# A change to a kernel

A Trainium2 kernel in raw Bass. Each change is traced through the code before it is run; then its result is given, and at the end why.

## The inputs

The reference program's inputs, by name, type and shape:

~~~text
L0_attn_a_x: float32 [4, 256, 512]
L0_attn_a_w_qkv: float32 [768, 512]
L0_attn_a_b_qkv: float32 [768]
L0_attn_a_w_o: float32 [512, 512]
L0_attn_a_b_o: float32 [512]
L0_attn_b_norm_w: float32 [512]
L0_attn_b_in_proj_w: float32 [18560, 512]
L0_attn_b_conv_w: float32 [10240, 4]
L0_attn_b_conv_b: float32 [10240]
L0_attn_b_dt_bias: float32 [128]
L0_attn_b_A_log: float32 [128]
L0_attn_b_Dp: float32 [128]
L0_attn_b_gnorm_w: float32 [8192]
L0_attn_b_out_proj_w: float32 [512, 8192]
L0_ffn_W_gate: float32 [1376, 512]
L0_ffn_W_up: float32 [1376, 512]
L0_ffn_W_down: float32 [512, 1376]
L1_attn_b_Wq: float32 [512, 512]
L1_attn_b_Wk: float32 [512, 512]
L1_attn_b_Wv: float32 [512, 512]
L1_attn_b_Wo: float32 [512, 512]
L1_ffn_gate_q: int32 [1376, 512]
L1_ffn_gate_scale: float32 [1376]
L1_ffn_gate_A: float32 [512, 32]
L1_ffn_gate_B: float32 [32, 1376]
L1_ffn_up_q: int32 [1376, 512]
L1_ffn_up_scale: float32 [1376]
L1_ffn_up_A: float32 [512, 32]
L1_ffn_up_B: float32 [32, 1376]
L1_ffn_down_q: int32 [512, 1376]
L1_ffn_down_scale: float32 [512]
L1_ffn_down_A: float32 [1376, 32]
L1_ffn_down_B: float32 [32, 512]
~~~

## The kernel

This version passes the check below. Parts that the changes do not touch are left out, as marked.

~~~python
from contextlib import ExitStack
import numpy as np
import concourse.bass as bass
from concourse import mybir
F32 = mybir.dt.float32
F32R = mybir.dt.float32r
BF16 = mybir.dt.bfloat16
I32 = mybir.dt.int32
ALU = mybir.AluOpType
ACT = mybir.ActivationFunctionType
AX = mybir.AxisListType
P = 128
BATCH, SEQ, D = 4, 256, 512
TOK = BATCH * SEQ
NT = TOK // P
KD = D // P
BT = SEQ // P
HALF = 512
# ... lines 19 to 26 left out
MH, MP, MG, MN, TAPS = 128, 64, 8, 128, 4
D_INNER = MH * MP
GF = D_INNER // MG
GM = GF // P
GH = MH // MG
STEPS = 2 * GM
NCOL = (GM + 2) * (TAPS + 1) + 2 * GM
# ... lines 34 to 36 left out
class Core:
    def __init__(self, nc, ctx):
# ... lines 39 to 45 left out
        sem = lambda name: ctx.enter_context(nc.semaphore(name))
# ... lines 47 to 83 left out
def norm_phase(nc, core, name, add=False, rms_col=None, whole=None):
# ... lines 85 to 87 left out
    with ExitStack() as ctx:
# ... lines 89 to 100 left out
        def evac(eng, half, f):
            out = high[:, f, half * HALF:(half + 1) * HALF]
            src = ps[:, half, f, :]
            if eng is nc.scalar:
                return eng.activation(out, src, ACT.Copy, scale=1.0 if wcol is None else wcol[:, f:f + 1])
# ... lines 106 to 108 left out
        def low_part(half, f):
            tok = slice(half * HALF, (half + 1) * HALF)
            src, hi, out = ps[:, half, f, :], core.xh[:, f, tok], core.xl[:, f, tok]
            if wcol is None:
                nc.vector.tensor_tensor(out, src, hi, ALU.subtract)
            else:
                nc.vector.scalar_tensor_tensor(out=out, in0=src, scalar=wcol[:, f:f + 1], in1=hi, op0=ALU.mult,
                                               op1=ALU.subtract)
# ... lines 117 to 121 left out
        def _(dve):
# ... lines 123 to 126 left out
            with dve.Fori(0, NT) as t:
                dve.bn_stats(st[:, t, :], core.x[:, t, :]).then_inc(s["stats"], 1)
            dve.wait_ge(s["stats"], NT * (run + 1))
            dve.tensor_tensor(DIFF, st[:, :, 1], st[:, :, 4], ALU.subtract)
# ... lines 131 to 144 left out
            for t in range(NT):
                ins = dve.tensor_scalar(xn[:, t, :], core.x[:, t, :], MEAN[:, t:t + 1], RSTD[:, t:t + 1],
                                        ALU.subtract, ALU.mult)
# ... lines 148 to 190 left out
    core.ln_links = links[0]
    core.ln_std += n_std
def slice_steps(eng, half, body):
    for f in range(2):
        body(f, FT * half + f, (half * FT + f) % 2)
    with eng.Fori(0, (FT - 2) // 2) as i:
# ... lines 197 to 204 left out
def ffn_phase(nc, core, name, w_gu, w_down):
    LAST = 2 * FT
    with ExitStack() as ctx:
# ... lines 208 to 221 left out
        (gu_high, gu_low, d_high, d_low, gate_ready, up_ready, silu_done, h_ready, h_high, h_low, down_done,
         acc_added) = (sem(n) for n in ("gu_high", "gu_low", "d_high", "d_low", "gate_ready", "up_ready", "silu_done",
# ... lines 224 to 237 left out
        def _(pe):
            for half in range(2):
                tok = slice(half * HALF, (half + 1) * HALF)
                def gate_up(step, slot):
                    pe.wait_ge(gu_low, step + 1)
                    for w, ready, used in ((0, gate_ready, silu_done), (1, up_ready, h_ready)):
# ... lines 244 to 249 left out
                def down(step, slot, first, last):
                    pe.wait_ge(d_low, step + 1)
                    if first and half:
                        pe.wait_ge(acc_added, 4)
                    pe.wait_ge(h_high, step + 1)
                    for t in range(4):
                        hi = hT_h[:, slot, t * P:(t + 1) * P]
                        pe.matmul(acc[:, t, :], hi, wd_h[:, slot, :], start=first, stop=False, skip_group_check=True)
# ... lines 258 to 270 left out
        def _(act):
            def silu_and_round(step, slot):
                act.wait_ge(gate_ready, step + 1)
# ... lines 274 to 277 left out
                act.activation(hT_h[:, slot, :], hT[:, slot, :], ACT.Copy).then_inc(h_high, 1)
            def work(f, step, slot):
# ... lines 280 to 282 left out
                act.activation(wgu_h[:, slot], wgu[:, slot], ACT.Copy).then_inc(gu_high, 1)
# ... lines 284 to 288 left out
                act.activation(wd_h[:, slot], wd[:, slot], ACT.Copy).then_inc(d_high, 1)
# ... lines 290 to 293 left out
        def _(pool):
            def rests(f, step, slot):
                pool.wait_ge(gu_high, step + 1)
                pool.tensor_tensor(wgu_l[:, slot], wgu[:, slot], wgu_h[:, slot], ALU.subtract).then_inc(gu_low, 1)
                pool.wait_ge(d_high, step + 1)
                pool.tensor_tensor(wd_l[:, slot], wd[:, slot], wd_h[:, slot], ALU.subtract).then_inc(d_low, 1)
# ... lines 300 to 302 left out
        def _(dve):
            def product(step, slot):
# ... lines 305 to 310 left out
                dve.tensor_tensor(hT_l[:, slot, :], hT[:, slot, :], hT_h[:, slot, :],
                                  ALU.subtract).then_inc(h_low, 1)
# ... lines 313 to 318 left out
def quant_ffn_phase(nc, core, name, w_gu, w_down, small):
    LAST = 2 * FT
    with ExitStack() as ctx:
# ... lines 322 to 340 left out
        gate = sb("gate", [P, HALF])
# ... lines 342 to 353 left out
        (small_loaded, scaled, lowx_ready, lowx_kept, gu_ready, d_ready, b_copied, gate_ready, up_ready,
         low_ready, low_kept, gate_kept, up_kept, silu_done, h_ready, h_high, h_low, down_done, lowh_kept, acc_scaled, rank_ready,
         x_added, acc_added) = (
            sem(n) for n in ("small_loaded", "scaled", "lowx_ready", "lowx_kept", "gu_ready",
                             "d_ready", "b_copied", "gate_ready", "up_ready", "low_ready", "low_kept", "gate_kept", "up_kept", "silu_done",
# ... lines 359 to 377 left out
        def _(pe):
# ... lines 379 to 390 left out
            for half in range(2):
# ... lines 392 to 403 left out
                def down(step, slot, first, last):
                    pe.wait_ge(d_ready, step + 1)
                    pe.wait_ge(h_ready, step + 1)
                    if first and half:
                        pe.wait_ge(acc_added, 4)
                    pe.matmul(ps_lowh[0:RANK, :], da_slot[:, slot, :], hT[:, slot, :], start=first, stop=last,
                              skip_group_check=True)
                    pe.wait_ge(h_high, step + 1)
                    for t in range(4):
                        pe.matmul(acc[:, t, :], hT_h[:, slot, t * P:(t + 1) * P], cd[:, slot, :], start=first,
# ... lines 414 to 419 left out
                def both(f, step, slot):
                    pe.wait_ge(gu_ready, step + 1)
                    pe.wait_ge(b_copied, step + 1)
                    codes_and_low(0, step, slot, gate_ready, gate_kept)
# ... lines 424 to 434 left out
        def _(act):
            for n in range(4):
                half, w = n // 2, n % 2
                act.wait_ge(lowx_ready, n + 1)
                act.activation(lowx[:, w, half * HALF:(half + 1) * HALF], (ps_low, ps_lowh)[w][0:RANK, :], ACT.Copy,
                               scale=LR_SCALE).then_inc(lowx_kept, 1)
            def copy_b(f, slot):
                act.activation(b_slot[:, slot, :, :], low_b[:, :, bass.ts(f, P)], ACT.Copy).then_inc(b_copied, 1)
            def keep_low(w, step):
# ... lines 444 to 446 left out
                act.activation(low[:, w, :], ps_low[:], ACT.Copy).then_inc(low_kept, 1)
            def round_h(step, slot):
                act.wait_ge(h_ready, step + 1)
                act.activation(hT_h[:, slot, :], hT[:, slot, :], ACT.Copy).then_inc(h_high, 1)
            def work(f, step, slot):
# ... lines 452 to 460 left out
                act.activation(sil[:], gate[:], ACT.Silu).then_inc(silu_done, 1)
# ... lines 462 to 467 left out
            def keep_lowh(half):
                act.wait_ge(down_done, FT * (half + 1))
                act.activation(lowh[:], ps_lowh[0:RANK, :], ACT.Copy, scale=LR_SCALE).then_inc(lowh_kept, 1)
# ... lines 471 to 476 left out
        def _(pool):
            pool.tensor_tensor(whole_x[:, :, HALF:], core.xh[:, :, HALF:], core.xl[:, :, HALF:],
                               ALU.add).then_inc(whole_ready[1], 1)
            def hidden(step, slot):
# ... lines 481 to 486 left out
                pool.tensor_tensor(hT_l[:, slot, :], hT[:, slot, :], hT_h[:, slot, :],
                                   ALU.subtract).then_inc(h_low, 1)
# ... lines 489 to 491 left out
        def _(dve):
# ... lines 493 to 503 left out
            def keep_gate(f, step):
                dve.wait_ge(gate_ready, step + 1)
                if not early(step, 1):
                    dve.wait_ge(silu_done, step)
                scale_and_add(0, f, step, gate).then_inc(gate_kept, 1)
# ... lines 509 to 545 left out
def across_batch_phase(nc, core, xT):
    B2 = BATCH * BATCH
    with ExitStack() as ctx:
# ... lines 549 to 563 left out
        def _(dve):
# ... lines 565 to 581 left out
            dve.tensor_tensor(ex[:], rows, mx[:].unsqueeze(2).broadcast_to((P, KD * BATCH, BATCH)),
                              ALU.subtract).then_inc(max_done, 1)
# ... lines 584 to 611 left out
def attention_phase(nc, core, name, w_qkv, w_o, kv_heads, causal, b_qkv=None, b_o=None):
# ... lines 613 to 626 left out
    with ExitStack() as ctx:
# ... lines 628 to 656 left out
        (w_loaded, xb_ready, piece_ready, piece_kept, v_ready, rotated, roped_ready, turned, qT_ready, k_dve, k_act,
         scores_ready, max_ready, probs_ready, pT_ready, pT_kept, pv_done, rec_ready, o_ready, oT_ready, oT_kept,
         out_ready, x_added, biased, tri_made) = (
            sem(n) for n in ("w_loaded", "xb_ready", "piece_ready", "piece_kept", "v_ready", "rotated",
# ... lines 661 to 668 left out
        def batches(eng, body):
            with eng.Fori(0, BATCH - 1) as b:
                body(b, False)
            body(BATCH - 1, True)
        def first(bn):
# ... lines 674 to 680 left out
        def _(sp):
            sp.dma_start(wq[:], w_qkv).then_inc(w_loaded, 16)
            sp.dma_start(wo[:], w_o).then_inc(w_loaded, 16)
            if bq is not None:
                sp.dma_start(bq[:], b_qkv.partition_broadcast(P)).then_inc(w_loaded, 16)
                sp.dma_start(bo[:], b_o.partition_broadcast(P)).then_inc(w_loaded, 16)
        @block.tensor
        def _(pe):
            def project(bn, i):
                t, at, width = pieces[i]
                if i == 0:
                    pe.wait_ge(xb_ready, bn + 1)
                    if not first(bn):
# ... lines 694 to 701 left out
            def turn(bn):
                pe.wait_ge(roped_ready, 2 * bn + 2)
                if not first(bn):
# ... lines 705 to 725 left out
            pe.wait_ge(w_loaded, 16 * n_small)
# ... lines 727 to 791 left out
        def _(dve):
            def keep_piece(bn, i):
                t, at, width = pieces[i]
                dve.wait_ge(piece_ready, N_PIECES * bn + i + 1)
                if i == 0 and not first(bn):
# ... lines 797 to 824 left out
            dve.wait_ge(w_loaded, 16 * n_small)
# ... lines 826 to 861 left out
        def _(pool):
            pool.sem_inc(x_added, X0)
            pool.wait_ge(w_loaded, 16 * n_small)
            def prepare(bn):
                if not first(bn):
# ... lines 867 to 869 left out
                if first(bn) and bo is not None:
# ... lines 871 to 873 left out
                for t in range(BT):
                    pool.wait_ge(piece_kept, N_PIECES * bn + N_PIECES // BT * (t + 1))
                    if t or not first(bn):
# ... lines 877 to 891 left out
            with pool.Fori(1, BATCH) as bn:
                prepare(bn)
        @block.scalar
        def _(act):
            def keep_piece(bn, i):
                t, at, width = pieces[i]
                act.wait_ge(piece_ready, N_PIECES * bn + i + 1)
                act.activation(raw[:, t, at:at + width], ps_x[:, 0:width], ACT.Copy).then_inc(piece_kept, 1)
            def keep_queries(bn):
                act.wait_ge(turned, 2 * bn + 1)
                act.activation(qT[:], ps_qT, ACT.Copy, scale=1.0 / float(HD) ** 0.5).then_inc(qT_ready, 1)
            def mask_keys_and_keep_values(bn):
                act.wait_ge(turned, 2 * bn + 2)
                act.activation(v[:], raw[:, :, D + KW:], ACT.Copy).then_inc(v_ready, 1)
                if kv_t > BANKS_K:
                    for g in range(HPT):
                        ins = act.activation(kT[:, BANKS_K:, g, :], ps_kT[:, BANKS_K:kv_t, :], ACT.Copy,
                                             scale=core.consts[:, C_HM + g:C_HM + g + 1])
                    ins.then_inc(k_act, 1)
            def keep_sums(b, t):
                act.wait_ge(oT_ready, 2 * b + t + 1)
                act.activation(oT[:], ps_x[:, :].rearrange("p (c q) -> p c q", q=P), ACT.Copy).then_inc(oT_kept, 1)
# ... lines 914 to 940 left out
def dt_phase(nc, core, mem, dram):
    with ExitStack() as ctx:
# ... lines 943 to 945 left out
        w_h, w_l = (sb(n, [P, KD, MH], F32R) for n in ("w_h", "w_l"))
# ... lines 947 to 953 left out
        expd, w_high, w_low = (sem(n) for n in ("expd", "w_high", "w_low"))
        block = ctx.enter_context(nc.Block())
        @block.sync
        def _(sp):
            sp.dma_start(w[:], dram["m_wdt"]).then_inc(loaded, 16)
            sp.dma_start(col[:, 0:1], dram["m_dtb"]).then_inc(loaded, 16)
            sp.dma_start(col[:, 1:2], dram["m_alog"]).then_inc(loaded, 16)
            sp.dma_start(mem.cols[:], dram["m_cols"]).then_inc(loaded, 16)
            sp.wait_ge(loaded, 64)
        @block.tensor
        def _(pe):
            pe.wait_ge(w_low, 1)
            for half in range(2):
                tok = slice(half * HALF, (half + 1) * HALF)
                for k in range(KD):
                    ins = split_product(pe, ps[:, half, :], w_h[:, k, :], w_l[:, k, :], core.xh[:, k, tok],
# ... lines 970 to 976 left out
        def _(act):
            act.wait_ge(loaded, 64)
            act.activation(w_h[:], w[:], ACT.Copy).then_inc(w_high, 1)
# ... lines 980 to 987 left out
        def _(dve):
# ... lines 989 to 993 left out
            dve.wait_ge(w_high, 1)
            dve.tensor_tensor(w_l[:], w[:], w_h[:], ALU.subtract).then_inc(w_low, 1)
# ... lines 996 to 1007 left out
            dve.tensor_tensor(mem.dec_l[:], dec[:], mem.dec_h[:], ALU.subtract)
            link(dve.memset(mem.start[:], 0.0))
            for b in range(2):
                dve.tensor_copy(mem.start[:, b * SEQ:b * SEQ + P], core.ident)
            dve.memset(mem.ones[:], 1.0)
            dve.wait_ge(turned, 1)
            dve.tensor_copy(mem.dt[:], ps_t[:])
def mix_phase(nc, core, mem, dram):
    with ExitStack() as ctx:
        sb = lambda n, shape, dt=F32: ctx.enter_context(nc.sbuf_tensor("mx_" + n, shape, dt))
        pb = lambda n, shape: ctx.enter_context(nc.psum_tensor("mx_" + n, shape, F32))
        sem = phase_semaphores(nc, ctx, "mx_")
        w = sb("w", [P, 2, 2, KD, P])
        w_h, w_l = (sb(n, [P, 2, 2, KD, P], F32R) for n in ("w_h", "w_l"))
        wout_h, wout_l = (sb(n, [P, GM, D], F32R) for n in ("wout_h", "wout_l"))
        yw_h, yw_l = (sb(n, [P, 2, 2, P], F32R) for n in ("yw_h", "yw_l"))
        cols = sb("cols", [P, NCOL])
        sel = sb("sel", [P, 2, 2, P], F32R)
        cacc = sb("cacc", [P, 2, HALF])
        G = sb("G", [P, BATCH, SEQ + P])
        hidT = sb("hidT", [P, 2, HALF])
        gateT = sb("gateT", [P, 2, HALF])
        hid = sb("hid", [P, 2, 4, P])
        L = sb("L", [P, 2, 2 * SEQ + 2 * P])
        M = sb("M", [P, 2, 2, 2 * SEQ + 2 * P])
        yg = sb("yg", [P, 2, HALF])
        yw = sb("yw", [P, GM, TOK])
        sqsum = sb("sqsum", [P, TOK])
        rms = sb("rms", [P, 3, NT])
        ps_hid = [pb(f"ps_hid{i}", [P, HALF]) for i in range(2)]
        ps_gate, ps_turn, ps_y, ps_misc = (pb(n, [P, HALF]) for n in ("ps_gate", "ps_turn", "ps_y", "ps_misc"))
        ps_dec = [pb(f"ps_dec{i}", [P, HALF]) for i in range(2)]
        flat_M = M[:, :, :, :].rearrange("p a b n -> p (a b n)")
        bT, cT = flat_M[:, 0:TOK], flat_M[:, TOK:2 * TOK]
        w_loaded = [sem(f"w_loaded{i}") for i in range(2)]
        AHEAD = {"conv_done": 2, "scanned": 2, "m_ready": 2, "gate_kept": 1, "gate_ready": 3, "values_kept": 1,
                 "y2_done": 2, "yg_done": 2, "yw_done": 2, "sq_added": 2, "out_added": 2, "out_ready": 1,
                 "g_ready": 4, "hidT_ready": 2, "sq_ready": 2, "w_low": 1}
        plain = ("w_high sel_ready part_high part_low part_used cols_ready hid_ready tap_done conv_chain g_kept turned dec_ready "
                 "y_ready sum_ready var_ready std_ready chain").split()
        s = {n: sem(n) for n in [*plain, *AHEAD]}
        block = ctx.enter_context(nc.Block())
        CONVS = STEPS + 4
        PAIRS = GM // 2
        SPLITS = 1 + GM + PAIRS
        LOADS = (SPLITS // 2, SPLITS - SPLITS // 2)
        UNITS = NT * PAIRS
        T1 = TAPS + 1
        def done(name, count):
            return AHEAD.get(name, 0) + count
        def col(i):
            return cols[:, i:i + 1]
        def column(i):
            return cols[:, bass.ds(i, 1)]
        def group_steps(eng, body):
            for q in range(4):
                body(q // 2, q, q)
            with eng.Fori(1, STEPS // 4 - 1) as i:
                for q in range(4):
                    body(2 * i + q // 2, 4 * i + q, q)
            for q in range(4):
                body(GM - 2 + q // 2, STEPS - 4 + q, q)
        def is_first(step):
            return isinstance(step, int) and step == 0
        def is_last(step):
# ... lines 1073 to 1089 stand in the diff
                def project(ps, slot, which, half):
                    tok = slice(half * HALF, (half + 1) * HALF)
                    for k in range(KD):
                        ins = split_product(pe, ps[:], w_h[:, slot, which, k, :], w_l[:, slot, which, k, :],
                                            core.xh[:, k, tok], core.xl[:, k, tok], k == 0, k == KD - 1)
                    return ins
                pe.wait_ge(s["w_low"], done("w_low", SPLITS * g + 1))
                for n in range(4):
                    pe.wait_ge(s["conv_done"], done("conv_done", CONVS * g + n - 1))
                    project(ps_hid[n % 2], 1, n // 2, n % 2).then_inc(s["hid_ready"], 1)
                def values_and_gate(tile, step, q):
                    half, slot = q % 2, q // 2
                    if half == 0:
                        pe.wait_ge(s["w_low"], done("w_low", SPLITS * g + tile + 2))
                    pe.wait_ge(s["conv_done"], done("conv_done", CONVS * g + 4 + step - 1))
                    project(ps_hid[half], slot, 0, half).then_inc(s["hid_ready"], 1)
                    pe.wait_ge(s["gate_kept"], done("gate_kept", STEPS * g + step))
                    project(ps_gate, slot, 1, half).then_inc(s["gate_ready"], 1)
                def decays(tile, step, q):
                    half = q % 2
                    if half == 0:
                        pe.wait_ge(s["sel_ready"], GM * g + tile + 1)
                    tok = slice(half * HALF, (half + 1) * HALF)
                    for hh in range(2):
                        pe.wait_ge(s["scanned"], done("scanned", 2 * (STEPS * g + step - 1) + hh + 1))
                        pe.matmul(ps_dec[hh][:], sel[:, q // 2, hh, :], mem.dec_h[:, tok], start=True, stop=False)
                        ins = pe.matmul(ps_dec[hh][:], sel[:, q // 2, hh, :], mem.dec_l[:, tok], start=False,
                                        stop=True)
                        ins.then_inc(s["dec_ready"], 1)
                def turn_values(step, q):
                    half = q % 2
                    pe.wait_ge(s["hidT_ready"], done("hidT_ready", CONVS * g + 4 + step + 1))
                    pe.wait_ge(s["values_kept"], done("values_kept", STEPS * g + step))
                    for t in range(4):
                        ins = pe.transpose(ps_turn[:, t * P:(t + 1) * P], hidT[:, half, t * P:(t + 1) * P],
                                           core.ident)
                    ins.then_inc(s["turned"], 1)
                def sums(step, q):
                    half = q % 2
                    pe.wait_ge(s["m_ready"], done("m_ready", 2 * (STEPS * g + step) + 2))
                    pe.wait_ge(s["values_kept"], done("values_kept", STEPS * g + step + 1))
                    pe.wait_ge(s["y2_done"], done("y2_done", STEPS * g + step))
                    for hh in range(2):
                        rows = slice(hh * MP, (hh + 1) * MP)
                        for b in range(2):
                            pe.matmul(ps_y[rows, b * SEQ:(b + 1) * SEQ], hid[:, half, 2 * b, rows],
                                      M[:, half, hh, b * SEQ:(b + 1) * SEQ], start=True, stop=False)
                            ins = pe.matmul(ps_y[rows, b * SEQ + P:(b + 1) * SEQ], hid[:, half, 2 * b + 1, rows],
                                            M[:, half, hh, 2 * SEQ + b * P:2 * SEQ + (b + 1) * P],
                                            start=False, stop=True)
                    ins.then_inc(s["y_ready"], 1)
                values_and_gate(0, 0, 0)
                pe.wait_ge(s["cols_ready"], g + 1)
                decays(0, 0, 0)
                pe.wait_ge(s["hidT_ready"], done("hidT_ready", CONVS * g + 4))
                pe.wait_ge(s["out_added"], done("out_added", NT * g))
                for b in range(BATCH):
                    if b >= 2:
                        pe.wait_ge(s["g_kept"], BATCH * g + b - 1)
                    ps = (ps_misc, ps_turn)[b % 2]
                    pe.matmul(ps[:, 0:SEQ], bT[:, b * SEQ:b * SEQ + P], cT[:, b * SEQ:(b + 1) * SEQ],
                              start=True, stop=True)
                    pe.matmul(ps[:, SEQ:SEQ + P], bT[:, b * SEQ + P:(b + 1) * SEQ],
                              cT[:, b * SEQ + P:(b + 1) * SEQ], start=True, stop=True).then_inc(s["g_ready"], 1)
                pe.wait_ge(s["g_kept"], BATCH * (g + 1))
                def step_of(tile, step, q):
                    if not is_first(step):
                        sums(step - 1, (q + 3) % 4)
                    turn_values(step, q)
                    if not is_last(step):
                        nxt = (tile if q % 2 == 0 else tile + 1, step + 1, (q + 1) % 4)
                        values_and_gate(*nxt)
                        decays(*nxt)
                group_steps(pe, step_of)
                sums(STEPS - 1, 3)
                pe.wait_ge(s["sq_added"], done("sq_added", STEPS * (g + 1)))
                pe.wait_ge(s["y2_done"], done("y2_done", STEPS * (g + 1)))
                for t in range(NT):
                    ins = pe.matmul(ps_y[:, t:t + 1], sqsum[:, t * P:(t + 1) * P], mem.ones[:], start=True, stop=True)
                ins.then_inc(s["sum_ready"], 1)
                for u in range(UNITS):
                    t, j = u // PAIRS, u % PAIRS
                    if j == 0:
                        pe.wait_ge(s["out_added"], done("out_added", NT * g + t - 1))
                    pe.wait_ge(s["part_low"], UNITS * g + u + 1)
                    if t == 0:
                        pe.wait_ge(s["w_low"], done("w_low", SPLITS * g + 1 + GM + j + 1))
                    ps = (ps_misc, ps_turn)[t % 2]
                    for m in range(2):
                        ins = split_product(pe, ps[:], yw_h[:, u % 2, m, :], yw_l[:, u % 2, m, :],
                                            wout_h[:, 2 * j + m, :], wout_l[:, 2 * j + m, :],
                                            j == 0 and m == 0, j == PAIRS - 1 and m == 1)
# ... lines 1182 to 1194 stand in the diff
                    act.wait_ge(s["hidT_ready"], done("hidT_ready", CONVS * g + unit - 1))
                    act.activation(cacc[:, half, :], ps_hid[half][:], ACT.Identity, scale=col(T1 * tile + TAPS - 1),
                                   bias=col(T1 * tile + TAPS)).then_inc(s["tap_done"], 1)
                def silu_of_conv(out, unit, half):
                    act.wait_ge(s["conv_done"], done("conv_done", CONVS * g + unit + 1))
                    act.activation(out, cacc[:, half, :], ACT.Silu).then_inc(s["hidT_ready"], 1)
                for n in range(4):
                    first_tap(GM + n // 2, n, n % 2)
                    if n:
                        m = n - 1
                        silu_of_conv((bT, cT)[m // 2][:, (m % 2) * HALF:(m % 2 + 1) * HALF], m, m % 2)
                silu_of_conv(cT[:, HALF:], 3, 1)
                def round_pair(j):
                    act.wait_ge(w_loaded[j % 2], 16 * (LOADS[j % 2] * g + (GM // 2 + j % 2) + j // 2 + 1))
                    act.wait_ge(s["out_ready"], done("out_ready", NT * g))
                    act.activation(wout_h[:, 2 * j:2 * j + 2, :], w[:, j % 2].rearrange("p a k n -> p a (k n)"),
                                   ACT.Copy).then_inc(s["w_high"], 1)
                def unit_used(u):
                    t, j = u // PAIRS, u % PAIRS
                    if j == PAIRS - 1:
                        act.wait_ge(s["out_ready"], done("out_ready", NT * g + t + 1))
                    else:
                        act.wait_ge(s["part_used"], (UNITS - NT) * g + (PAIRS - 1) * t + j + 1)
                def round_unit(u):
                    t, j = u // PAIRS, u % PAIRS
                    if u < 2:
                        act.wait_ge(s["yw_done"], done("yw_done", STEPS * (g + 1)))
                    else:
                        unit_used(u - 2)
                    act.activation(yw_h[:, u % 2], yw[:, 2 * j:2 * j + 2, t * P:(t + 1) * P],
                                   ACT.Copy).then_inc(s["part_high"], 1)
                def weigh_and_square(tile, step, q):
                    half = q % 2
                    act.wait_ge(s["yg_done"], done("yg_done", STEPS * g + step + 1))
                    act.activation(yw[:, tile, half * HALF:(half + 1) * HALF], yg[:, half, :], ACT.Copy,
                                   scale=col(T1 * (GM + 2) + GM + tile)).then_inc(s["yw_done"], 1)
                    act.wait_ge(s["yw_done"], done("yw_done", STEPS * g + step + 1))
                    act.activation(yg[:, half, :], yg[:, half, :], ACT.Square).then_inc(s["sq_ready"], 1)
                def step_of(tile, step, q):
                    half = q % 2
                    first_tap(tile, 4 + step, half)
                    if is_first(step):
                        for b in range(BATCH):
                            act.wait_ge(s["g_ready"], done("g_ready", BATCH * g + b + 1))
                            act.activation(G[:, b, :], (ps_misc, ps_turn)[b % 2][:, 0:SEQ + P],
                                           ACT.Copy).then_inc(s["g_kept"], 1)
                    act.wait_ge(s["gate_ready"], done("gate_ready", STEPS * g + step + 1))
                    act.wait_ge(s["yg_done"], done("yg_done", STEPS * g + step - 1))
                    act.activation(gateT[:, half, :], ps_gate[:], ACT.Silu).then_inc(s["gate_kept"], 1)
# ... lines 1244 to 1250 stand in the diff
                    step_of(step // 2, step, step % 4)
# ... lines 1252 to 1273 stand in the diff
                    pool.wait_ge(s["w_high"], SPLITS * g + 1 + GM + j + 1)
                    pool.tensor_tensor(wout_l[:, 2 * j:2 * j + 2, :], w[:, j % 2].rearrange("p a k n -> p a (k n)"),
                                       wout_h[:, 2 * j:2 * j + 2, :], ALU.subtract).then_inc(s["w_low"], 1)
                def add_squares(step, q):
                    half = q % 2
                    total = sqsum[:, half * HALF:(half + 1) * HALF]
                    pool.wait_ge(s["sq_ready"], done("sq_ready", STEPS * g + step + 1))
                    pool.wait_ge(s["sq_added"], done("sq_added", STEPS * g + step - 1))
                    pool.tensor_tensor(total, total, yg[:, half, :], ALU.add).then_inc(s["sq_added"], 1)
                def step_of(tile, step, q):
                    half = q % 2
                    for hh in range(2):
                        pool.wait_ge(s["scanned"], done("scanned", 2 * (STEPS * g + step) + hh + 1))
                        for lo, n, g0 in ((0, SEQ, 0), (2 * SEQ, P, SEQ)):
                            ins = pool.tensor_tensor(
                                M[:, half, hh, lo:lo + 2 * n].rearrange("p (b i) -> p b i", b=2),
                                L[:, hh, lo:lo + 2 * n].rearrange("p (b i) -> p b i", b=2),
# ... lines 1291 to 1297 stand in the diff
                        rest_of_pair(step - (STEPS - PAIRS + 1))
# ... lines 1299 to 1304 stand in the diff
                def pick_heads(tile, slot):
                    dve.tensor_copy(sel[:, slot], core.consts[:, bass.ds(C_ID + GH * g + 2 * tile, 2)].unsqueeze(
                        2).broadcast_to((P, 2, P))).then_inc(s["sel_ready"], 1)
                pick_heads(0, 0)
                dve.tensor_copy(cols[:], mem.cols[:, g, :])
                dve.memset(sqsum[:], 0.0).then_inc(s["cols_ready"], 1)
                dve.wait_ge(s["cols_ready"], g + 1)
                def conv(tile, unit, half):
                    pick = col if isinstance(tile, int) else column
                    acc = cacc[:, half, :].rearrange("p (b s) -> p b s", b=2)
                    src = ps_hid[half][:, :].rearrange("p (b s) -> p b s", b=2)
                    dve.wait_ge(s["tap_done"], CONVS * g + unit + 1)
                    for back in range(1, TAPS):
                        if back > 1:
                            dve.wait_ge(s["conv_chain"], 2 * (CONVS * g + unit) + back - 1)
                        ins = dve.scalar_tensor_tensor(
                            out=acc[:, :, back:], in0=src[:, :, 0:SEQ - back], scalar=pick(T1 * tile + TAPS - 1 - back),
                            in1=acc[:, :, back:], op0=ALU.mult, op1=ALU.add)
                        ins.then_inc(s["conv_chain" if back < TAPS - 1 else "conv_done"], 1)
                for n in range(4):
                    conv(GM + n // 2, n, n % 2)
                def scans(step, q):
                    for hh in range(2):
                        dve.wait_ge(s["dec_ready"], 2 * (STEPS * g + step) + hh + 1)
                        dve.wait_ge(s["m_ready"], done("m_ready", 2 * (STEPS * g + step - 1) + hh + 1))
                        dve.tensor_tensor_scan(L[:, hh, 0:2 * SEQ], ps_dec[hh][:], mem.start[:], 0.0,
                                               ALU.mult, ALU.add)
                        for b in range(2):
                            ins = dve.tensor_tensor_scan(L[:, hh, 2 * SEQ + b * P:2 * SEQ + (b + 1) * P],
                                                         ps_dec[hh][:, b * SEQ + P:(b + 1) * SEQ], core.ident, 0.0,
                                                         ALU.mult, ALU.add)
                        ins.then_inc(s["scanned"], 1)
                def gated(tile, step, q):
                    half = q % 2
                    pick = col if isinstance(tile, int) else column
                    dve.wait_ge(s["y_ready"], STEPS * g + step + 1)
                    dve.wait_ge(s["sq_added"], done("sq_added", STEPS * g + step - 1))
                    dve.scalar_tensor_tensor(out=yg[:, half, :], in0=hidT[:, half, :], scalar=pick(T1 * (GM + 2) + tile),
                                             in1=ps_y[:], op0=ALU.mult, op1=ALU.add).then_inc(s["y2_done"], 1)
                    dve.wait_ge(s["y2_done"], done("y2_done", STEPS * g + step + 1))
                    dve.wait_ge(s["gate_kept"], done("gate_kept", STEPS * g + step + 1))
                    dve.tensor_tensor(yg[:, half, :], yg[:, half, :], gateT[:, half, :], ALU.mult).then_inc(s["yg_done"], 1)
                def keep_values(tile, step, q):
                    half = q % 2
                    dve.wait_ge(s["turned"], STEPS * g + step + 1)
                    dts = mem.dt[:, 4 * half:4 * half + 4, bass.ds(GH * g + 2 * tile, 2)]
                    dve.tensor_tensor(hid[:, half].rearrange("p t (h d) -> p t h d", h=2),
                                      ps_turn[:, :].rearrange("p (t h d) -> p t h d", t=4, h=2),
                                      dts.unsqueeze(3).broadcast_to((P, 4, 2, MP)), ALU.mult).then_inc(
                                          s["values_kept"], 1)
                def rest_of_unit(u):
                    t, j = u // PAIRS, u % PAIRS
                    dve.wait_ge(s["part_high"], UNITS * g + u + 1)
                    dve.tensor_tensor(yw_l[:, u % 2], yw[:, 2 * j:2 * j + 2, t * P:(t + 1) * P], yw_h[:, u % 2],
                                      ALU.subtract).then_inc(s["part_low"], 1)
                def add_to_residual(t):
                    dve.wait_ge(s["out_ready"], done("out_ready", NT * g + t + 1))
                    xt = core.x[:, t, :]
                    dve.scalar_tensor_tensor(out=xt, in0=(ps_misc, ps_turn)[t % 2][:], scalar=rms[:, 2, t:t + 1],
                                             in1=xt, op0=ALU.mult, op1=ALU.add).then_inc(s["out_added"], 1)
                def step_of(tile, step, q):
                    if q % 2 == 0 and not (isinstance(step, int) and step == STEPS - 2):
                        pick_heads(tile + 1, 1 - q // 2)
# ... lines 1368 to 1373 left out
                gated(GM - 1, STEPS - 1, 3)
                dve.wait_ge(s["sum_ready"], g + 1)
                dve.tensor_scalar(rms[:, 0, :], ps_y[:, 0:NT], 1.0 / (GM * P), EPS, ALU.mult,
# ... lines 1377 to 1382 left out
                for u in range(4, UNITS):
                    rest_of_unit(u)
                    if u % PAIRS == 1:
                        add_to_residual(u // PAIRS - 1)
# ... lines 1387 to 1395 left out
def mamba_phase(nc, core, dram):
    with ExitStack() as ctx:
        mem = MixerArrays(nc, ctx)
        dt_phase(nc, core, mem, dram)
        mix_phase(nc, core, mem, dram)
def program(nc, dram, out, parts=None):
    with ExitStack() as ctx:
        core = Core(nc, ctx)
        load_phase(nc, core, dram["x"], dram["consts"])
        for part in parts or ("attn0", "ffn0", "mamba", "ffn0", "across", "ffn1", "attn1", "ffn1"):
            if part == "attn0":
                norm_phase(nc, core, "na0")
                attention_phase(nc, core, "a0", dram["a0_w"], dram["a0_wo"], KV_HEADS, True,
                                dram["a0_b"], dram["a0_bo"])
            elif part == "attn1":
                norm_phase(nc, core, "na1")
                attention_phase(nc, core, "a1", dram["a1_w"], dram["a1_wo"], HEADS, False)
            elif part == "ffn0":
                norm_phase(nc, core, f"nf{core.ln_runs}")
                ffn_phase(nc, core, f"f{core.ln_runs}", dram["f0_gu"], dram["f0_down"])
            elif part == "ffn1":
                norm_phase(nc, core, f"nf{core.ln_runs}")
                quant = {k: dram["f1_" + k] for k in ("a", "da", "b", "db", "s_gu", "s_d")}
                quant_ffn_phase(nc, core, f"f{core.ln_runs}", dram["f1_gu"], dram["f1_down"], quant)
            elif part == "across":
                with nc.sbuf_tensor("xT", [P, KD, TOK], F32) as xT:
                    norm_phase(nc, core, "nab", whole=xT)
                    across_batch_phase(nc, core, xT)
            elif part == "mamba":
                norm_phase(nc, core, "nm", add=True, rms_col=dram["m_norm"])
                mamba_phase(nc, core, dram)
        store_phase(nc, core, out)
def rope_tables():
    inv = (1.0 / np.float32(10000.0) ** (np.arange(0, HD, 2, dtype=np.float32) / np.float32(HD))).astype(np.float32)
    ang = np.arange(SEQ, dtype=np.float32)[:, None] * inv[None, :]
    cos, sin = np.cos(ang).astype(np.float32), np.sin(ang).astype(np.float32)
    return np.concatenate([cos, cos], 1), np.concatenate([-sin, sin], 1)
def constants():
    c = np.zeros((P, NCONST), np.float32)
    c[:, C_ID:C_ID + P] = np.eye(P, dtype=np.float32)
    c[:, C_HM:C_HM + HPT] = np.arange(P)[:, None] // HD == np.arange(HPT)[None, :]
    cos, sin = rope_tables()
    c[:, C_COS:C_COS + BT * HD] = cos.reshape(BT, P, HD).transpose(1, 0, 2).reshape(P, BT * HD)
    c[:, C_SIN:C_SIN + BT * HD] = sin.reshape(BT, P, HD).transpose(1, 0, 2).reshape(P, BT * HD)
    c[:, C_TRI:C_TRI + P] = np.where(np.arange(P)[None, :] > np.arange(P)[:, None], MASKED, 0.0)
    return c
def k_major(w):
    return np.ascontiguousarray(w.T.reshape(w.shape[1] // P, P, w.shape[0]).transpose(1, 0, 2))
def pad_to(a, n, axis):
    shape = list(a.shape)
    shape[axis] = n - shape[axis]
    return np.concatenate([a, np.zeros(shape, a.dtype)], axis)
def ffn_tiles(gate, up, down):
    g, u = (pad_to(w, F_PAD, 0).reshape(FT, P, KD, P).transpose(0, 3, 2, 1) for w in (gate, up))
    return (np.ascontiguousarray(np.stack([g, u], 2)),
            np.ascontiguousarray(pad_to(down, F_PAD, 1).T.reshape(FT, P, D)))
def layout(i):
    a = {k: np.asarray(v) for k, v in i.items()}
    d = {"x": a["L0_attn_a_x"].reshape(TOK, D), "consts": constants()}
    w, b = a["L0_attn_a_w_qkv"], a["L0_attn_a_b_qkv"]
    halves = np.concatenate([np.arange(0, HD, 2), np.arange(1, HD, 2)])
    group = HEADS // KV_HEADS
    q_rows = (np.arange(D).reshape(KV_HEADS, group, HD).transpose(1, 0, 2)[:, :, halves]).reshape(-1)
    k_rows = D + np.arange(KV_HEADS * HD).reshape(KV_HEADS, HD)[:, halves].reshape(-1)
    v_rows = D + KV_HEADS * HD + np.arange(KV_HEADS * HD)
    rows = np.concatenate([q_rows, k_rows, v_rows])
    d["a0_w"] = k_major(w[rows])
    d["a0_b"] = b[rows]
    o_cols = np.arange(D).reshape(KV_HEADS, group, HD).transpose(1, 0, 2).reshape(-1)
    d["a0_wo"] = k_major(a["L0_attn_a_w_o"][:, o_cols])
    d["a0_bo"] = a["L0_attn_a_b_o"]
    d["a1_w"] = k_major(np.concatenate([a["L1_attn_b_" + n] for n in ("Wq", "Wk", "Wv")], 0))
    d["a1_wo"] = k_major(a["L1_attn_b_Wo"])
    d["f0_gu"], d["f0_down"] = ffn_tiles(a["L0_ffn_W_gate"], a["L0_ffn_W_up"], a["L0_ffn_W_down"])
    q = {k[7:]: v for k, v in a.items() if k.startswith("L1_ffn_")}
    d["f1_gu"], d["f1_down"] = ffn_tiles(q["gate_q"], q["up_q"], q["down_q"])
    d["f1_a"] = np.ascontiguousarray(
        np.stack([q[n].reshape(KD, P, RANK).transpose(1, 0, 2) for n in ("gate_A", "up_A")], 1))
    d["f1_da"] = np.ascontiguousarray(pad_to(q["down_A"], F_PAD, 0).reshape(FT, P, RANK).transpose(1, 0, 2))
    d["f1_b"] = np.ascontiguousarray(np.stack([pad_to(q[n], F_PAD, 1) for n in ("gate_B", "up_B")], 1))
    d["f1_db"] = q["down_B"]
    d["f1_s_gu"] = np.stack([pad_to(q[n], F_PAD, 0).reshape(FT, P).T for n in ("gate_scale", "up_scale")], 1)
    d["f1_s_d"] = q["down_scale"]
# ... lines 1479 to 1487 stand in the diff
    t_hid = taps[:D_INNER].reshape(MG, GM, P, TAPS + 1)
    t_bc = taps[D_INNER:].reshape(2, MG, P, TAPS + 1).transpose(1, 0, 2, 3)
    cols = np.concatenate([t_hid, t_bc], 1).transpose(2, 0, 1, 3).reshape(P, MG, -1)
    per_feature = lambda v: v.reshape(MG, GM, P).transpose(2, 0, 1)
    dp = per_feature(np.repeat(a["L0_attn_b_Dp"], MP))
    d["m_cols"] = np.ascontiguousarray(np.concatenate([cols, dp, per_feature(a["L0_attn_b_gnorm_w"])], 2))
    d["m_dtb"] = a["L0_attn_b_dt_bias"][:, None]
    d["m_alog"] = a["L0_attn_b_A_log"][:, None]
    d["m_norm"] = np.ascontiguousarray(a["L0_attn_b_norm_w"].reshape(KD, P).T)
    return {k: np.ascontiguousarray(v) for k, v in d.items()}
def kernel(**inputs):
    import concourse.bacc as _bacc
    from concourse.bass_utils import run_bass_kernel_spmd as _run
    nc = _bacc.Bacc("TRN2", target_bir_lowering=False, num_devices=1)
    arrays = layout(inputs)
    dram = {k: nc.dram_tensor(f"in_{k}", v.shape, mybir.dt.from_np(v.dtype), kind="ExternalInput").ap()
            for k, v in arrays.items()}
    out = nc.dram_tensor("out_x", (TOK, D), F32, kind="ExternalOutput").ap()
    program(nc, dram, out)
    r = _run(nc, [{f"in_{k}": v for k, v in arrays.items()}], core_ids=[0])
    return r.results[0]["out_x"].reshape(BATCH, SEQ, D)
~~~

## The check

Each version is built for the chip and then run in the instruction-level simulator with its race detector on. The run must end, and the outputs must be finite and agree with the reference within bounds. A version can fail by a data race, a semaphore race, a deadlock, NaN or inf, wrong values, a read of memory that it has not written, or a refusal by the build. The simulator fills memory that was never written with NaN and refuses most reads of bytes that still belong to an earlier tile.

## Change 1, to the kernel above

~~~diff
--- before.py
+++ after.py
@@ -1073,17 +1073,21 @@
             return isinstance(step, int) and step == STEPS - 1
         @block.sync
         def _(sp):
+            sp.dma_start(w[:, 1], dram["m_first"][0, 0]).then_inc(w_loaded[1], 16)
+            sp.dma_start(w[:, 0], dram["m_first"][0, 1]).then_inc(w_loaded[0], 16)
             with sp.Fori(0, MG) as g:
-                sp.wait_ge(s["w_low"], done("w_low", SPLITS * g))
-                sp.dma_start(w[:, 1], dram["m_wbc"][g]).then_inc(w_loaded[1], 16)
-                with sp.Fori(0, GM // 2) as i:
-                    for j in range(2):
-                        sp.wait_ge(s["w_low"], done("w_low", SPLITS * g + 2 * i + j))
-                        sp.dma_start(w[:, j], dram["m_w"][g, 2 * i + j]).then_inc(w_loaded[j], 16)
+                def load_tile(tile):
+                    sp.wait_ge(s["w_low"], done("w_low", SPLITS * g + tile))
+                    sp.dma_start(w[:, tile % 2], dram["m_w"][g, tile - 1]).then_inc(w_loaded[tile % 2], 16)
+                for tile in range(1, GM):
+                    load_tile(tile)
                 for j in range(PAIRS):
                     sp.wait_ge(s["w_low"], done("w_low", SPLITS * g + GM + j))
                     sp.dma_start(w[:, j % 2].rearrange("p a k n -> p a (k n)"),
                                  dram["m_wout"][g, :, 2 * j:2 * j + 2]).then_inc(w_loaded[j % 2], 16)
+                for i in range(2):
+                    sp.wait_ge(s["w_low"], done("w_low", SPLITS * (g + 1) - 1 + i))
+                    sp.dma_start(w[:, 1 - i], dram["m_first"][g + 1, i]).then_inc(w_loaded[1 - i], 16)
         @block.tensor
         def _(pe):
             with pe.Fori(0, MG) as g:
@@ -1182,13 +1186,13 @@
                     ins.then_inc(s["out_ready"] if j == PAIRS - 1 else s["part_used"], 1)
         @block.scalar
         def _(act):
+            def round_weights(slot, loads, gates):
+                act.wait_ge(w_loaded[slot], 16 * loads)
+                act.wait_ge(s["gate_ready"], done("gate_ready", gates))
+                act.activation(w_h[:, slot], w[:, slot], ACT.Copy).then_inc(s["w_high"], 1)
+            round_weights(1, 1, 0)
+            round_weights(0, 1, 0)
             with act.Fori(0, MG) as g:
-                def round_weights(slot, loads, gates):
-                    act.wait_ge(w_loaded[slot], 16 * loads)
-                    act.wait_ge(s["gate_ready"], done("gate_ready", STEPS * g + gates))
-                    act.activation(w_h[:, slot], w[:, slot], ACT.Copy).then_inc(s["w_high"], 1)
-                round_weights(1, LOADS[1] * g + 1, 0)
-                round_weights(0, LOADS[0] * g + 1, -2)
                 act.wait_ge(s["cols_ready"], g + 1)
                 def first_tap(tile, unit, half):
                     act.wait_ge(s["hid_ready"], CONVS * g + unit + 1)
@@ -1244,7 +1248,8 @@
                     silu_of_conv(hidT[:, half, :], 4 + step, half)
                     nxt = tile + 1
                     if half == 0 and nxt < GM:
-                        round_weights(nxt % 2, LOADS[nxt % 2] * g + nxt // 2 + 1 + nxt % 2, 2 * (nxt - 1))
+                        round_weights(nxt % 2, LOADS[nxt % 2] * g + nxt // 2 + 1 + nxt % 2,
+                                      STEPS * g + 2 * (nxt - 1))
                     if not is_first(step):
                         weigh_and_square(tile if q % 2 else tile - 1, step - 1, (q + 3) % 4)
                 for step in range(STEPS):
@@ -1252,22 +1257,25 @@
                     if step >= STEPS - PAIRS:
                         round_pair(step - (STEPS - PAIRS))
                 weigh_and_square(GM - 1, STEPS - 1, 3)
-                for u in range(4):
+                for u in range(2):
                     round_unit(u)
                 act.wait_ge(s["var_ready"], g + 1)
                 act.activation(rms[:, 1, :], rms[:, 0, :], ACT.Sqrt).then_inc(s["std_ready"], 1)
-                for u in range(4, UNITS):
+                for u in range(2, UNITS):
                     round_unit(u)
+                    if u in (UNITS // 2, UNITS // 2 + PAIRS):
+                        i = int(u > UNITS // 2)
+                        round_weights(1 - i, LOADS[1 - i] * (g + 1) + 1, STEPS * (g + 1))
         @block.gpsimd
         def _(pool):
             for name, count in AHEAD.items():
                 pool.sem_inc(s[name], count)
+            def rest_of_weights(slot, g, index):
+                pool.wait_ge(s["w_high"], SPLITS * g + index + 1)
+                pool.tensor_tensor(w_l[:, slot], w[:, slot], w_h[:, slot], ALU.subtract).then_inc(s["w_low"], 1)
+            rest_of_weights(1, 0, 0)
+            rest_of_weights(0, 0, 1)
             with pool.Fori(0, MG) as g:
-                def rest_of_weights(slot, index):
-                    pool.wait_ge(s["w_high"], SPLITS * g + index + 1)
-                    pool.tensor_tensor(w_l[:, slot], w[:, slot], w_h[:, slot], ALU.subtract).then_inc(s["w_low"], 1)
-                rest_of_weights(1, 0)
-                rest_of_weights(0, 1)
                 pool.wait_ge(s["g_kept"], BATCH * (g + 1))
                 pool.wait_ge(s["cols_ready"], g + 1)
                 def rest_of_pair(j):
@@ -1291,7 +1299,7 @@
                                 G[:, 2 * half:2 * half + 2, g0:g0 + n], ALU.mult)
                         ins.then_inc(s["m_ready"], 1)
                     if half == 0 and not (isinstance(step, int) and step == STEPS - 2):
-                        rest_of_weights(1 - q // 2, tile + 2)
+                        rest_of_weights(1 - q // 2, g, tile + 2)
                     if not is_first(step):
                         add_squares(step - 1, (q + 3) % 4)
                     if isinstance(step, int) and step > STEPS - PAIRS:
@@ -1299,6 +1307,8 @@
                 group_steps(pool, step_of)
                 add_squares(STEPS - 1, 3)
                 rest_of_pair(PAIRS - 1)
+                rest_of_weights(1, g + 1, 0)
+                rest_of_weights(0, g + 1, 1)
         @block.vector
         def _(dve):
             with dve.Fori(0, MG) as g:
@@ -1479,9 +1489,11 @@
     w = a["L0_attn_b_in_proj_w"]
     gate = w[:D_INNER].reshape(MG, GM, P, KD, P)
     hid = w[D_INNER:2 * D_INNER].reshape(MG, GM, P, KD, P)
-    d["m_w"] = np.ascontiguousarray(np.stack([hid, gate], 2).transpose(0, 1, 5, 2, 4, 3))
+    tiles = np.stack([hid, gate], 2).transpose(0, 1, 5, 2, 4, 3)
+    d["m_w"] = np.ascontiguousarray(tiles[:, 1:])
     bc = w[2 * D_INNER:2 * D_INNER + 2 * MG * MN].reshape(2, MG, P, KD, P)
-    d["m_wbc"] = np.ascontiguousarray(bc.transpose(1, 4, 0, 3, 2))
+    first = np.stack([bc.transpose(1, 4, 0, 3, 2), tiles[:, 0]], 1)
+    d["m_first"] = np.concatenate([first, first[:1]], 0)
     d["m_wdt"] = k_major(w[2 * D_INNER + 2 * MG * MN:])
     d["m_wout"] = np.ascontiguousarray(a["L0_attn_b_out_proj_w"].T.reshape(MG, GM, P, D).transpose(0, 2, 1, 3))
     taps = np.concatenate([a["L0_attn_b_conv_w"], a["L0_attn_b_conv_b"][:, None]], 1)
~~~

### Trace

1. Hunks in order.
 - Sync: two loads from `m_first[0]` go before the loop. The `m_wbc` load and the `Fori` tile loads become `load_tile` 1..7. Two loads of `m_first[g + 1, i]` into `w[:, 1 - i]` go at the loop's end.
 - Scalar: `round_weights` is hoisted and takes a full `gates` count; slots 1 and 0 are rounded before the loop.
 - Scalar, `step_of`: the gate count gains `STEPS * g`.
 - Scalar, units: 2 units instead of 4 before the Sqrt; the next group's slots are rounded at u = 16 and u = 20.
 - GpSimd: `rest_of_weights` is hoisted and takes `g`; two calls go before the loop and two at its end, with `g + 1`.
 - Host: `m_w` loses tile 0; `m_first` has MG + 1 entries of (bc, tile 0).

2. Constants: D_INNER = 8192, GF = 1024, GM = 8, STEPS = 16, PAIRS = 4, SPLITS = 13, LOADS = (6, 7), NT = 8, UNITS = 32. `AHEAD` gives `w_low` 1 in advance, so `done("w_low", n)` means n real increments.

3. Sequence of split indices in group g, with slots of `w`. Index 0 is bc, slot 1. Index 1 is tile 0, slot 0. Indices 2..8 are tiles 1..7, slots 1,0,1,0,1,0,1. Indices 9..12 are pairs 0..3, slots 0,1,0,1. Index 13 is the next bc, slot 1, and 14 the next tile 0, slot 0. Index n is finished when real `w_low` reaches 13g + n + 1. Slots alternate except at 12 → 13, where slot 1 comes twice.

4. Host shapes. bc transposed by (1,4,0,3,2) is [MG, P, 2, KD, P]; `tiles[:, 0]` is [MG, P, 2, KD, P]. Stacked on axis 1 this gives [8, 2, P, 2, KD, P], and the concatenation makes 9. `m_first[8]` at g = 7 is in bounds. `m_w` has 7 tiles, and `tile - 1` runs 0..6. These close.

5. Tile loads. Tile 1 (slot 1) waits for real 13g + 1, so bc is consumed. Tile 2 (slot 0) waits for 13g + 2, so tile 0 is consumed. Tile 7 waits for 13g + 7, past tile 5 at index 6. All close by `done("w_low", SPLITS * g + tile)`.

6. Pair loads wait for 13g + 8 + j. Pair 0 needs tile 6 (index 7, count 8); pair 1 needs tile 7 (count 9); pair 2 needs pair 0 (count 10); pair 3 needs pair 1 (count 11). Each wait is exact.

7. Next-group loads: `sp.wait_ge(s["w_low"], done("w_low", SPLITS * (g + 1) - 1 + i))`. For i = 0 the wait is real 13g + 12 and the target is `w[:, 1]`. Its last user is pair 3, index 12, finished at 13g + 13. The wait is one short. For i = 1 the wait is 13g + 13, target slot 0, last user pair 2 at 13g + 12: sufficient. The removed line `done("w_low", SPLITS * g)` had waited for all 13 before loading bc.

8. Does some other order protect pair 3? At g = 0 the 12th real increment is GpSimd's `rest_of_pair(2)`, called at step 15 (`step - (STEPS - PAIRS + 1)` = 2). After it on GpSimd come `add_squares(STEPS - 1, 3)` and then `rest_of_pair(PAIRS - 1)`, whose `tensor_tensor` reads `w[:, 1]` and makes the 13th. The DMA needs only the 12th, so the sync queue may issue it before that read. `add_squares(15)` first waits for `sq_ready` of step 15, which comes from the final `weigh_and_square` after `sums(15)`; the window is therefore wide, and the sync engine has no further wait. The GpSimd read of pair 3's weights and the DMA write of the same 4 KiB per partition are unordered.

9. Is Scalar's read safe at least? `round_pair(3)` runs after Scalar's `step_of(15)`. GpSimd's 12th increment needs `w_high` 12, from `round_pair(2)`, and `sq_ready` for step 14, which is made inside Scalar's `step_of(15)`. Neither follows `round_pair(3)`. So Scalar's read of `w[:, 1]` is also unordered with the new DMA.

10. The pair 3 load itself was issued at count 11, and nothing in the 12th increment proves it landed. Both DMAs write `w[:, 1]` and both raise `w_loaded[1]`. The Trainium skill's DMA page states that two DMAs on one queue are not ordered in their writes, and that two in flight sharing a semaphore can meet each other's waits. Scalar's wait for 16 * 7 = 112 could in principle be met partly by the bc load. This is a secondary semaphore weakness that grows out of the same missing count.

11. Remaining load counts. At u = 16 the slot 1 wait is 16 * (7(g+1) + 1), the eighth load at g = 0. At u = 20 the slot 0 wait is 16 * (6(g+1) + 1), the seventh. In-loop counts: tile 1 gives 7g + 2, tile 2 gives 6g + 2; pair 3 gives 7g + (4 + 1) + 1 + 1 = 7g + 7. These agree.

12. `w_h` reuse. At u = 16, `gate_ready` real 16(g + 1) means all gate projections finished, so the PE has left both slots. GpSimd writes `w_l` only after `w_high` 13g + 14, which follows that wait. The prologue's `done("gate_ready", 0)` is 3, met by the `sem_inc` loop that GpSimd runs first.

13. Deadlock question: do 2 units before the Sqrt starve Vector? Vector's variance `tensor_scalar` follows directly on `sum_ready`; the lines after it are left out. A Vector wait for `part_high` 3 before `var_ready` is not visible. The u = 16 rounding needs the new load, which needs `w_low` 12, and `gate_ready` real 16(g + 1), and nothing there waits on units. GpSimd's closing calls wait for `w_high` from u = 16 and 20, without a cycle.

14. Forecast. The certain fault is the early overwrite of `w[:, 1]`: the wait names 13g + 12 where pair 3 needs 13g + 13. It exists in group 0 on every schedule, and the reader on GpSimd comes after the very increment that releases the DMA. The race detector should report the DMA write against the pair 3 accesses. Wrong output weights and the semaphore race on `w_loaded[1]` are consequences ranked behind it.

Verdict before the run: it fails with a data race (chance of passing: 4 in 100).

### Result

The version failed with a data race.

~~~text
RaceCondition: Single-core race (core 0)
WRITE(mx_w) without proper synchronization with prior op READ(mx_w) which is Activation instruction #484, but this WRITE is only synchronized with Activation instructions through #483. The current op is SDMA packets on HWDGE queue of SP (qSPDynamicHW) engines 0,1,2,3,4,5,6,7,8,9,10,11,12,13,14,15 (#68 on engine 0).
Prior Instruction I-4823 : ACT Activation wait:S[mx_out_ready]>=R[Activation_tmp_4751] out=[dt.float32r@mx_wout_h_set+3072:[[4096, 128], [1, 1024]]] in=[dt.float32@mx_w_set+1024:[[2048, 128], [1, 1024]], 0, 1, 0] func=ActivationFunctionType.Copy  update:S[mx_w_high]++1
Current Instruction I-3099 :  SP DMACopy out=[dt.float32@mx_w_set+1024:[[2048, 128], [1, 1024]], R64[SP_bcreg0_lo:SP_bcreg0_hi]] in=[dt.float32@in_m_first_set:R[SP_tmp_3097][[1024, 128], [1, 1024]], R64[SP_bcreg0_lo:SP_bcreg0_hi]] queue=qSPDynamicHW mode=Copy oob_is_err=True cce_op=AluOpType.bypass single_packet=False ant_dge_precooked=True  update:S[mx_w_loaded1]+=16
~~~

## Trying a fix

Step 7 found it; step 9 names the reported pair: I-4823 is `round_pair(3)`, reading `mx_w_set+1024` into `mx_wout_h_set+3072`, Activation #484, while I-3099 covers only #483. The slot 1 load must wait for real `w_low` 13(g + 1), which also orders GpSimd's read.

~~~diff
--- before.py
+++ after.py
@@ -1087,5 +1087,5 @@
                                  dram["m_wout"][g, :, 2 * j:2 * j + 2]).then_inc(w_loaded[j % 2], 16)
                 for i in range(2):
-                    sp.wait_ge(s["w_low"], done("w_low", SPLITS * (g + 1) - 1 + i))
+                    sp.wait_ge(s["w_low"], done("w_low", SPLITS * (g + 1)))
                     sp.dma_start(w[:, 1 - i], dram["m_first"][g + 1, i]).then_inc(w_loaded[1 - i], 16)
         @block.tensor
~~~

The thirteenth real increment follows both reads of pair 3 and the landing of its load, so overwrite and shared `w_loaded[1]` count are ordered. Slot 0 keeps its old wait of 13g + 13. No cycle appears: `round_pair(3)` and `rest_of_pair(3)` precede everything that needs the new load. The remaining risk is a fault hidden behind this one, chiefly Vector's left-out lines around the Sqrt, now preceded by two units. Chance of passing: 88 in 100.

The patched version passed the check.

The pass confirms that the full count orders the slot 1 load in the simulator; the patched version was not run on a chip. The patch cures the fault and keeps the prefetch. It gives up only the early issue of that load before pair 3 is finished. The slot 0 load still waits for 13g + 13, as before the patch, where pair 2 needs 13g + 12; no run tried the smaller count. "Remaining risk" in the left-out Vector lines did not materialise in the simulator.

## Why change 1 failed

A buffer may be reloaded only after its last reader; the rule comes from the code and the message. Before the change, `done("w_low", SPLITS * g)` at the head of the loop supplied the full count. A chip is exposed as well (not run): the Trainium skill's overview calls unsynchronised access to the same memory a real hazard, and GpSimd could subtract the old `wout_h` from newly loaded weights.

The trace in hindsight. The forecast of a data race was right. Step 7 decided it, and step 9 found the exact pair that the message names, through `sq_ready` of step 14; step 14 puts GpSimd's read in front instead, a read that is exposed as well. Step 10's second fault, the pair 3 and bc loads both in flight on `w_loaded[1]`, is real in the printed code and absent from the patched version, whose 13th increment implies that pair 3's load has landed. Step 13 rested on left-out Vector lines; the pass of the patched version settles in the simulator its doubt about two units before the Sqrt, and it bears out the load counts of step 11.

To carry over. When a prefetch for the next loop trip moves to the end of the current one, number every use of each slot and check that the wait covers that slot's last reader, especially where the alternation breaks and one slot comes twice running, as at split 12 to 13 here.
